# A change to a kernel

A Trainium2 kernel in raw Bass. Each change is traced through the code before it is run; then its result is given, and at the end why.

## The inputs

From the reference program:

~~~python
kernel_name = 'mk_gnn_resnorm_d4_gnn_r8_d339b7'
~~~

The reference program's inputs, by name, type and shape:

~~~text
x: float32 [6250, 128]
src: int32 [106250]
dst: int32 [106250]
edge_type_4: int32 [106250]
edge_weight1: float32 [106250, 1]
node_type_3: int32 [6250]
L0_gnn_W: float32 [128, 128]
L0_gnn_W_self: float32 [128, 128]
L0_gnn_a_in: float32 [4, 64]
L0_gnn_a_out: float32 [4, 64]
L0_gnn_bias: float32 [128]
L0_gnn_ln_gamma: float32 [128]
L0_gnn_ln_beta: float32 [128]
L1_gnn_W_in: float32 [3, 128, 128]
L1_gnn_b_in: float32 [3, 128]
L1_gnn_Wk: float32 [2, 3, 128, 128]
L1_gnn_bk: float32 [2, 3, 128]
L1_gnn_Wq: float32 [2, 3, 128, 128]
L1_gnn_bq: float32 [2, 3, 128]
L1_gnn_Wv: float32 [2, 3, 128, 128]
L1_gnn_bv: float32 [2, 3, 128]
L1_gnn_Wa: float32 [2, 3, 128, 128]
L1_gnn_ba: float32 [2, 3, 128]
L1_gnn_a_rel: float32 [2, 4, 4, 32, 32]
L1_gnn_m_rel: float32 [2, 4, 4, 32, 32]
L1_gnn_mu: float32 [2, 4, 4]
L1_gnn_skip: float32 [2, 3]
L2_gnn_W: float32 [128, 128]
L2_gnn_b: float32 [128]
L3_gnn_edge_w: float32 [1, 128]
L3_gnn_edge_b: float32 [128]
L3_gnn_w1: float32 [128, 128]
L3_gnn_b1: float32 [128]
L3_gnn_w2: float32 [128, 128]
L3_gnn_b2: float32 [128]
L3_gnn_res_w: float32 [128, 128]
L3_gnn_res_b: float32 [128]
L3_gnn_eps: float32 [1]
L3_gnn_gamma: float32 [128]
L3_gnn_beta: float32 [128]
~~~

## The kernel

This version passes the check below. Parts that the changes do not touch are left out, as marked.

~~~python
from contextlib import ExitStack
import concourse.bass as bass
from concourse import mybir
P = 128
N = 6250
E = 106250
D = 128
H = 4
HD = D // H
R = 4
T = 3
NB = -(-N // P)
NP = NB * P
EC = -(-E // (P * 16)) * 16
NT = 880
# ... lines 16 to 26 left out
AX = mybir.AxisListType
# ... lines 28 to 32 left out
class Space:
    def __init__(self, nc, tag):
        self.nc, self.tag, self.ctx, self.sems = nc, tag, ExitStack(), []
# ... lines 36 to 47 left out
    def sem(self, name):
        self.sems.append(self.nc.alloc_semaphore(f"{self.tag}_{name}"))
        return self.sems[-1]
    def block(self):
        return self.ctx.enter_context(self.nc.Block())
class Passed:
    def __init__(self, pool, sem):
        self.pool, self.sem = pool, sem
    def __call__(self):
        self.pool.sem_inc(self.sem, 1)
class Chain:
    def __init__(self, eng, sem):
        self.eng, self.sem, self.n = eng, sem, 0
    def __call__(self, ins):
        self.n += 1
        ins.then_inc(self.sem, 1)
        self.eng.wait_ge(self.sem, self.n)
def pairs(eng, count, chunk):
    for b in (0, 1):
        chunk(b, 0, b, True)
# ... lines 68 to 81 stand in the diff
    leads = [lead for _, lead in stages]
    first, last = -max(leads), n - min(leads)
    begin = (2 - min(leads) + 1) // 2
    end = max((n - max(leads)) // 2, begin)
    def step(s, i, b):
        for stage, lead in stages:
            if not isinstance(s, int) or 0 <= s + lead < n:
                stage(s + lead, i + (b + lead) // 2, (b + lead) % 2)
    for t in range(first, 2 * begin):
        step(t, t // 2, t % 2)
    if end > begin:
        with eng.Fori(begin, end) as i:
            for b in (0, 1):
                step(i * 2 + b, i, b)
    for t in range(2 * end, last):
        step(t, t // 2, t % 2)
# ... lines 98 to 101 left out
def cols3(ap):
    return ap.rearrange("p (a b) -> p a b", b=1)
def load_inputs(nc, g, a):
    with Space(nc, "ld") as s:
        loaded, made, chain, cast = s.sem("loaded"), s.sem("made"), s.sem("chain"), s.sem("cast")
# ... lines 107 to 110 left out
        full = E // EC
        block = s.block()
        @block.sync
        def _(sp):
            sp.wait_ge(chain, 3)
            sp.dma_start(g.X[:, 0:NB - 1, :], a.x[0:(NB - 1) * P, :].rearrange("(n p) w -> p n w", p=P)).then_inc(loaded, 16)
            sp.dma_start(g.X[0:N - (NB - 1) * P, NB - 1, :], a.x[(NB - 1) * P:N, :]).then_inc(loaded, 16)
            for k, src in enumerate((a.src, a.dst, a.edge_type)):
                sp.dma_start(keys[0:full, k, :], src[0:full * EC].rearrange("(p c) -> p c", c=EC)).then_inc(loaded, 16)
                sp.dma_start(keys[full:full + 1, k, 0:E - full * EC],
                             src[full * EC:E].rearrange("(p c) -> p c", p=1)).then_inc(loaded, 16)
            w = a.edge_weight.rearrange("e o -> (e o)")
            sp.dma_start(g.EW[0:full, :], w[0:full * EC].rearrange("(p c) -> p c", c=EC)).then_inc(loaded, 16)
            sp.dma_start(g.EW[full:full + 1, 0:E - full * EC],
                         w[full * EC:E].rearrange("(p c) -> p c", p=1)).then_inc(loaded, 16)
# ... lines 126 to 131 left out
        def _(pool):
            pool.memset(g.ident[:, :], 0.0).then_inc(made, 1)
            pool.iota(g.iota[:, :], pattern=[[1, P]], base=0, channel_multiplier=0,
                      allow_small_or_imprecise_dtypes=True).then_inc(made, 1)
            pool.memset(g.before[:, :], 1.0).then_inc(made, 1)
            pool.wait_ge(made, 3)
            pool.affine_select(out=g.ident[:, :], in_=g.ident[:, :], compare_op=ALU.not_equal, fill=1.0,
                               base=0, pattern=[[-1, P]], channel_multiplier=1).then_inc(made, 1)
            pool.affine_select(out=g.before[:, :], in_=g.before[:, :], compare_op=ALU.is_gt, fill=0.0,
                               base=0, pattern=[[1, P]], channel_multiplier=-1).then_inc(made, 1)
        @block.vector
        def _(v):
# ... lines 144 to 147 left out
            v.memset(g.X[:, :, :], 0.0)
# ... lines 149 to 151 left out
            v.wait_ge(made, 5)
# ... lines 153 to 164 left out
def count_keys(nc, g, k, tag):
    with Space(nc, tag) as s:
        staged, hot, counted = s.sem("staged"), s.sem("hot"), s.sem("counted")
        chain, summed, made = s.sem("chain"), s.sem("summed"), s.sem("made")
# ... lines 169 to 177 left out
        first = s.sb("first", [NB, NT])
        full = s.sb("full", [NB, NT])
# ... lines 180 to 186 left out
        def _(pool):
            pool.iota(first[:, :], pattern=[[P, NT]], base=0, channel_multiplier=0,
                      allow_small_or_imprecise_dtypes=True).then_inc(made, 1)
        @block.vector
        def _(v):
# ... lines 192 to 214 left out
            link(v.tensor_reduce(endc[:, :], diag[:, :], AX.X, ALU.add))
            v.wait_ge(made, 1)
            v.tensor_scalar(full[:, :], first[:, :], endc[:, 0:1], None, ALU.is_ge).then_inc(summed, 1)
# ... lines 218 to 227 left out
        def _(pe):
# ... lines 229 to 243 left out
            for q in (0, 1):
                pe.matmul(pn[:, q, 0:HT], g.ones[0:NB, :], full[:, q * HT:(q + 1) * HT],
                          start=True, stop=True).then_inc(summed, 1)
def place_edges(nc, g, k, slots, tag):
    with Space(nc, tag) as s:
        staged, hot, turned, copied_b = s.sem("staged"), s.sem("hot"), s.sem("turned"), s.sem("copied_b")
# ... lines 250 to 261 left out
        before = s.sb("before", [P, CH, P])
# ... lines 263 to 283 left out
        def _(v):
# ... lines 285 to 291 left out
            def stage(c, i, b):
                move(v, dig[:, b, :, :], g.DIG[:, k, ds(c * CH, CH), :]).then_inc(staged, 1)
            def one_hots(c, i, b):
                v.wait_ge(staged, c + 1)
                if old(c):
# ... lines 297 to 315 left out
            def finish(c, i, b):
# ... lines 317 to 319 left out
                if old(c):
# ... lines 321 to 324 left out
                v.tensor_reduce(pos[:, b, :], hits[:, b, :, :], AX.X, ALU.add).then_inc(ranked, 1)
# ... lines 326 to 336 left out
            pipeline(v, 2 * EI, (finish, -1), (one_hots, 1), (keep_earlier, 0), (count_up, 0), (stage, 2))
        @block.tensor
        def _(pe):
            def turn_and_tally(c, i, b):
                pe.wait_ge(hot, c + 1)
                if old(c, 1):
# ... lines 343 to 347 left out
                if old(c):
# ... lines 349 to 353 left out
            def equal_digits(c, i, b):
                pe.wait_ge(copied_b, c + 1)
                if old(c, 1):
# ... lines 357 to 360 left out
            def find(c, i, b):
# ... lines 362 to 364 left out
                if old(c):
# ... lines 366 to 372 left out
            pipeline(pe, 2 * EI, (turn_and_tally, 1), (find, 0), (equal_digits, 1))
        @block.scalar
        def _(act):
            def chunk(c, i, b, first):
# ... lines 377 to 379 left out
                act.activation(otb[:, b, :, :], pt[:, 0, :, :], ACT.Copy).then_inc(copied_b, 1)
                act.activation(otf[:, b, :, :], pt[:, 0, :, :], ACT.Copy).then_inc(copied_f, 1)
# ... lines 382 to 398 left out
def slot_tables(nc, g, k, slots, flags, tag):
    with Space(nc, tag) as s:
        loaded, chain, turned, back, out = s.sem("loaded"), s.sem("chain"), s.sem("turned"), s.sem("back"), s.sem("out")
        copied = s.sem("copied")
# ... lines 403 to 418 left out
        def _(v):
# ... lines 420 to 429 left out
            if k == 1:
                v.scalar_tensor_tensor(out=g.KVROW[:, 0:NT], in0=r[:, :, 0], scalar=float(R), in1=r[:, :, 2],
# ... lines 432 to 435 left out
            link(v.tensor_copy(local4[:, :].rearrange("p (t h) -> p t h", h=H),
                               cols3(g.LOCAL[:, k, :]).to_broadcast([P, NTP, H])))
            v.wait_ge(copied, TB // 4)
# ... lines 439 to 449 left out
            for m in range(TB // 4):
                v.wait_ge(back, 2 + m)
                o = pt[:, m % 2, :].rearrange("p (t h) -> p t h", h=H)
                v.tensor_copy(g.LAST[:, k, m * P:(m + 1) * P], o[:, :, 0]).then_inc(copied, 1)
        @block.scalar
        def _(act):
            for m in range(TB // 4):
                act.wait_ge(turned, m + 1)
                act.activation(xl[:, m * 512:(m + 1) * 512], pt[:, m % 2, :], ACT.Copy).then_inc(copied, 1)
        @block.tensor
        def _(pe):
            pe.wait_ge(chain, 5)
            for m in range(TB // 4):
                if m >= 2:
                    pe.wait_ge(copied, m - 1)
# ... lines 465 to 469 left out
            for m in range(TB // 4):
                pe.wait_ge(copied, TB // 4 if m < 2 else TB // 4 + m - 1)
# ... lines 472 to 475 left out
def edge_logits(nc, g, k, table, width, rowidx, node, nw, score, voff, stash, tag):
    with Space(nc, tag) as s:
        index_ok, gathered = s.sem("index_ok"), [s.sem(f"gathered{b}") for b in (0, 1)]
        stored = [s.sem(f"stored{b}") for b in (0, 1)]
        staged, hot, turned, copied, spread = (s.sem(x) for x in ("staged", "hot", "turned", "copied", "spread"))
# ... lines 481 to 495 left out
        def _(pool):
            passed = Passed(pool, waited)
            def chunk(c, i, b, first):
                pool.wait_ge(index_ok, c + 1)
                if not first:
                    pool.wait_ge(logit, c - 1)
                    pool.wait_ge(stored[b], i * 16)
# ... lines 503 to 509 left out
        def _(sp):
            def chunk(c, i, b, first):
                sp.wait_ge(gathered[b], i * (16 * CH) + 16 * CH)
                sp.dma_start(stash[ds(c, 1), :, :].rearrange("o p (j w) -> (o p) j w", j=CH),
                             G[:, b, :, voff:voff + D]).then_inc(stored[b], 16)
            pairs(sp, NI, chunk)
            for b in (0, 1):
                sp.wait_ge(stored[b], NI * 16)
        @block.scalar
        def _(act):
            def index(c, i, b):
                if old(c):
                    act.wait_ge(gathered[b], i * (16 * CH))
                act.activation(idx[:, b, :], rowidx[:, ds(c * CH, CH)], ACT.Copy).then_inc(index_ok, 1)
            def copy(c, i, b):
                act.wait_ge(turned, c + 1)
                if old(c):
                    act.wait_ge(spread, c - 1)
                act.activation(OT[:, b, :, :], pt[:, b, :, :], ACT.Copy).then_inc(copied, 1)
            pipeline(act, 2 * NI, (copy, 0), (index, 2))
        @block.vector
        def _(v):
            def stage(c, i, b):
                move(v, loc[:, b, :], g.LOCAL[:, k, ds(c * CH, CH)]).then_inc(staged, 1)
            def one_hots(c, i, b):
                v.wait_ge(staged, c + 1)
                if old(c):
# ... lines 537 to 541 left out
            def logits(c, i, b):
                v.wait_ge(spread, c + 1)
# ... lines 544 to 550 left out
                else:
                    v.tensor_tensor(prod[:, :, :], pe_x[:, b, :, :], sc, ALU.mult).then_inc(raw, 1)
                    v.wait_ge(raw, c + 1)
                    v.tensor_reduce(red[:, b, :, :], prod[:, :, :].rearrange("p j (h d) -> p j h d", h=H),
                                    AX.X, ALU.add).then_inc(kinked, 1)
                v.wait_ge(kinked, c + 1)
                v.tensor_tensor(g.LG[:, ds(c * CH, CH), :], red[:, b, :, :],
                                cols3(neg[:, b, :]).to_broadcast([P, CH, H]), ALU.add).then_inc(logit, 1)
            pipeline(v, 2 * NI, (one_hots, 1), (logits, 0), (stage, 2))
        @block.tensor
        def _(pe):
            def turn(c, i, b):
                pe.wait_ge(hot, c + 1)
                if old(c):
                    pe.wait_ge(copied, c - 1)
                for j in range(CH):
                    last = pe.transpose(pt[:, b, j, :], O[:, b, j, :], g.ident_b[:, :])
                last.then_inc(turned, 1)
            def to_edges(c, i, b):
# ... lines 570 to 572 left out
                pe.wait_ge(copied, c + 1)
                if old(c):
# ... lines 575 to 577 left out
                last.then_inc(spread, 1)
            pipeline(pe, 2 * NI, (turn, 1), (to_edges, 0))
def segment_max(nc, g, k, flags, tag):
    with Space(nc, tag) as s:
        loaded, turned, copied, scanned, back, taken = (s.sem(x) for x in ("loaded", "turned", "copied", "scanned", "back", "taken"))
# ... lines 583 to 600 left out
        def _(act):
            for m in range(M4):
                act.wait_ge(turned, m + 1)
                act.activation(xt[:, m * 512:(m + 1) * 512], pt[:, m % 2, :], ACT.Copy).then_inc(copied, 1)
            for m in range(M4):
                act.wait_ge(back, m + 1)
                act.activation(fw[:, m * P:(m + 1) * P, 0:H],
                               pt[:, m % 2, :].rearrange("p (t h) -> p t h", h=H), ACT.Copy).then_inc(taken, 1)
        @block.vector
        def _(v):
            v.memset(fw[:, :, H:H + 1], 1.0).then_inc(init, 1)
            v.wait_ge(loaded, 16)
            v.wait_ge(copied, M4)
# ... lines 614 to 616 left out
            def stage(c, i, b):
                move(v, loc[:, b, :], g.LAST[:, k, ds(c * CH, CH)]).then_inc(staged, 1)
            def one_hots(c, i, b):
                v.wait_ge(staged, c + 1)
                if old(c):
# ... lines 622 to 630 left out
            pipeline(v, 2 * NI, (one_hots, 1), (keep, 0), (stage, 2))
# ... lines 632 to 634 left out
            link(v.tensor_tensor(mt[:, :, 0:H], mt[:, :, 0:H],
                                 mt[:, :, H:H + 1].to_broadcast([P, NT, H]), ALU.add))
# ... lines 637 to 644 left out
        def _(pe):
            for m in range(M4):
                if m >= 2:
                    pe.wait_ge(copied, m - 1)
# ... lines 649 to 671 left out
def edge_sums(nc, g, k, stash, tag):
    with Space(nc, tag) as s:
        arrived = [s.sem(f"arrived{b}") for b in (0, 1)]
        staged, hot, turned, copied, spread, wide = (s.sem(x) for x in ("staged", "hot", "turned", "copied", "spread", "wide"))
# ... lines 676 to 691 left out
        def _(sp):
            def load(c, i, b):
                if old(c):
# ... lines 695 to 697 left out
            pipeline(sp, NC, (load, 0))
        @block.scalar
        def _(act):
            def copies(c, i, b):
                if old(c):
                    act.wait_ge(spread, c - 1)
                act.activation(mx[:, b, :, :], g.MX[:, ds(c * CH, CH), :], ACT.Copy).then_inc(mx_ok, 1)
                act.wait_ge(turned, c + 1)
                act.activation(OT[:, b, :, :], pt[:, 0, :, :], ACT.Copy).then_inc(copied, 1)
                if old(c):
                    act.wait_ge(summed, (c - 1) * CH)
                act.activation(O[:, b, :, :], OB[:, b, :, :], ACT.Copy).then_inc(wide, 1)
# ... lines 710 to 712 left out
            pipeline(act, NC, (copies, 0), (power, 0))
        @block.vector
        def _(v):
            v.memset(g.ACC[:, :, :], 0.0).then_inc(init, 1)
            v.wait_ge(init, 1)
            def stage(c, i, b):
                move(v, loc[:, b, :], g.LOCAL[:, k, ds(c * CH, CH)]).then_inc(staged, 1)
            def one_hots(c, i, b):
                v.wait_ge(staged, c + 1)
                if old(c):
# ... lines 723 to 727 left out
            def shift(c, i, b):
                v.wait_ge(spread, c + 1)
                if old(c):
# ... lines 731 to 733 left out
            def weigh_and_add(c, i, b, weigh=True):
                if old(c, 1):
# ... lines 736 to 738 left out
                if weigh:
                    v.wait_ge(arrived[b], i * 16 + 16)
                    v.wait_ge(powered, c + 1)
                    if old(c):
                        v.wait_ge(summed, (c - 1) * CH)
                for j in range(CH):
                    if weigh:
                        v.tensor_tensor(WV[:, b, j, 0:D].rearrange("p (h d) -> p h d", h=H),
                                        V[:, b, j, :].rearrange("p (h d) -> p h d", h=H),
                                        WV[:, b, j, D:D + H].rearrange("p (h o) -> p h o", o=1).to_broadcast([P, H, HD]),
                                        ALU.mult).then_inc(weighted, 1)
                    if old(c, 1):
                        if j % 3 == 0:
                            v.wait_ge(summed, (c - 1) * CH + min(j + 3, CH))
                        if old(c, 2) or j:
# ... lines 754 to 756 left out
            pipeline(v, NC, (weigh_and_add, 0), (shift, 1), (one_hots, 2), (stage, 3))
# ... lines 758 to 760 left out
        def _(pe):
            def turn(c, i, b):
                pe.wait_ge(hot, c + 1)
                if old(c, 1):
                    pe.wait_ge(copied, c)
                for j in range(CH):
                    last = pe.transpose(pt[:, 0, j, :], OB[:, b, j, :], g.ident_b[:, :])
                last.then_inc(turned, 1)
            def to_edges(c, i, b):
                pe.wait_ge(copied, c + 1)
                pe.wait_ge(mx_ok, c + 1)
                if old(c, 1):
# ... lines 773 to 775 left out
                last.then_inc(spread, 1)
            def sums(c, i, b):
                pe.wait_ge(wide, c + 1)
                for j in range(CH):
                    if old(c) and j % 3 == 0:
# ... lines 781 to 783 left out
            pipeline(pe, NC, (turn, 1), (to_edges, 1), (sums, 0))
def plain_sums(nc, g, table, weight, tag):
    w = D + 2 if weight else D
    with Space(nc, tag) as s:
# ... lines 788 to 811 left out
        def _(act):
            def chunk(c, i, b, first):
                if not first:
                    act.wait_ge(gathered[b], i * (16 * CH))
                act.activation(idx[:, b, :], g.OTHER[:, k, ds(c * CH, CH)], ACT.Copy).then_inc(index_ok, 1)
                if weight:
                    if not first:
                        act.wait_ge(summed, c - 1)
                    act.activation(G[:, b, :, D:D + 2], cols3(g.WEIGHT[:, ds(c * CH, CH)]).to_broadcast([P, CH, 2]),
                                   ACT.Copy).then_inc(put, 1)
# ... lines 822 to 866 left out
def attention_tables(nc, g, a, table, tag):
    with Space(nc, tag) as s:
        loaded, cleared = s.sem("loaded"), s.sem("cleared")
        held, turned, copied, made, scored, evac, packed = (s.sem(x) for x in (
            "held", "turned", "copied", "made", "scored", "evac", "packed"))
# ... lines 872 to 876 left out
        row = s.sb("row", [P, 2, W0])
# ... lines 878 to 880 left out
        stored = [s.sem(f"stored{b}") for b in (0, 1)]
        block = s.block()
        @block.sync
        def _(sp):
            sp.wait_ge(cleared, 1)
            with nc.allow_non_contiguous_dma(reason="attention vectors into a block diagonal, once"):
                for v_, vec in enumerate((a.a_in, a.a_out)):
                    for h in range(H):
                        for half in (0, 1):
                            col = (half * 2 + v_) * H + h
                            sp.dma_start(A[h * HD:(h + 1) * HD, col:col + 1],
# ... lines 892 to 941 stand in the diff
        w = s.sb("w", [P, T, D])
        bias = s.sb("bias", [T, D])
        tm = s.sb("tm", [P, 2, T])
        xm = s.sb("xm", [P, 2, T, D])
        xt = s.sb("xt", [P, 2, T, P])
        mt = s.sb("mt", [T, 2, P])
        tms = s.sem("tms")
        pt = s.ps("pt", [P, 2, 512])
        pb = s.ps("pb", [P, 2, 512])
        block = s.block()
        @block.sync
        def _(sp):
# ... lines 954 to 1001 stand in the diff
        mu = s.sb("mu", [P, R * H])
        tm = s.sb("tm", [P, 2, T])
        xm = s.sb("xm", [P, 2, T, D])
        xt = s.sb("xt", [P, 2, T, P])
        mt = s.sb("mt", [T, 2, P])
        kv = s.sb("kv", [P, 2, 2, P])
        row = s.sb("row", [P, 2, R, 2 * D])
        pt = s.ps("pt", [P, 2, 512])
        pb = s.ps("pb", [P, 2, 512])
        pk = s.ps("pk", [P, 4, 512])
        stored = [s.sem(f"stored{b}") for b in (0, 1)]
        block = s.block()
        @block.sync
        def _(sp):
            for m, (Wm, Bm) in enumerate(((a.Wk, a.bk), (a.Wv, a.bv), (a.Wq, a.bq))):
                sp.dma_start(w[:, m, :, :], Wm[l].rearrange("t i o -> i t o")).then_inc(loaded, 16)
                sp.dma_start(bias[:, m, :], Bm[l]).then_inc(loaded, 16)
            sp.dma_start(mu[:, :], a.mu[l].rearrange("(o r) h -> o (r h)", o=1).to_broadcast([P, R * H])).then_inc(loaded, 16)
            sp.wait_ge(cleared, 1)
            for m, rel in enumerate((a.a_rel, a.m_rel)):
# ... lines 1022 to 1032 stand in the diff
        def _(v):
            v.memset(bd[:, :, :, :], 0.0).then_inc(cleared, 1)
            v.wait_ge(loaded, 16 * 15)
            v.tensor_scalar(mu[:, :], mu[:, :], float(HD) ** -0.5, None, ALU.mult).then_inc(scaled, 1)
# ... lines 1037 to 1087 stand in the diff
                    o = pb[:, b, m * P:(m + 1) * P]
                    for t in range(T):
                        pe.matmul(o, w[:, m, t, :], xt[:, b, t, :], start=(t == 0), stop=False)
                    pe.matmul(o, bias[:, m, :], mt[:, b, :], start=False, stop=True)
                o = pb[:, b, 2 * P:2 * P + D]
# ... lines 1093 to 1122 stand in the diff
        self.chain, self.ask, self.ans = s.sem("chain"), s.sem("ask"), s.sem("ans")
        self.loaded = s.sem("loaded")
        self.jobs = []
    def run(self, loads, body, stores=()):
        s = self.s
        block = s.block()
        stored = s.sem("stored")
        count = {}
# ... lines 1131 to 1135 left out
        def _(v):
# ... lines 1137 to 1143 left out
            count["n"] = link.n
        @block.scalar
        def _(act):
# ... lines 1147 to 1149 left out
            if stores:
                act.wait_ge(self.chain, count["n"])
                for dst, src in stores:
                    act.dma_start(dst, src).then_inc(stored, 16)
                act.wait_ge(stored, 16 * len(stores))
def norm_rows(v, link, fn, buf, sq, st):
    full = [P, NB, D]
    link(v.tensor_reduce(st[:, 0, :], buf, AX.X, ALU.add))
    link(v.tensor_scalar(st[:, 0, :], st[:, 0, :], -1.0 / D, None, ALU.mult))
    link(v.tensor_tensor(buf, buf, cols3(st[:, 0, :]).to_broadcast(full), ALU.add))
    link(v.tensor_tensor(sq, buf, buf, ALU.mult))
    link(v.tensor_reduce(st[:, 1, :], sq, AX.X, ALU.add))
    link(v.tensor_scalar(st[:, 1, :], st[:, 1, :], 1.0 / D, 1e-5, ALU.mult, ALU.add))
    fn(lambda act: act.activation(st[:, 2, :], st[:, 1, :], ACT.Sqrt))
    link(v.reciprocal(st[:, 2, :], st[:, 2, :]))
    link(v.tensor_tensor(buf, buf, cols3(st[:, 2, :]).to_broadcast(full), ALU.mult))
def row_of(ap):
    return ap.rearrange("(o d) -> o d", o=1).to_broadcast([P, D])
def by_tile(row):
    return row.rearrange("p (o d) -> p o d", o=1).to_broadcast([P, NB, D])
def attention_mean(v, link, g, eps, rec, dst):
    link(v.tensor_scalar(rec, g.ACC[:, :, D:D + H], eps, None, ALU.add))
    link(v.reciprocal(rec, rec))
    for h in range(H):
        last = v.tensor_tensor(dst[:, :, h * HD:(h + 1) * HD], g.ACC[:, :, h * HD:(h + 1) * HD],
                               rec[:, :, h:h + 1].to_broadcast([P, NB, HD]), ALU.mult)
    link(last)
def add_direction(nc, g, tag):
    with Space(nc, tag) as s:
        rec = s.sb("rec", [P, NB, H])
        sq = s.sb("sq", [P, NB, D])
        def body(v, link, fn):
            attention_mean(v, link, g, 1e-8, rec[:, :, :], sq)
            link(v.tensor_tensor(g.HH[:, :, :], g.HH[:, :, :], sq[:, :, :], ALU.add))
        Wide(nc, g, s).run([], body)
def close_l0(nc, g, a, tag):
    with Space(nc, tag) as s:
        sq = s.sb("sq", [P, NB, D])
        st = s.sb("st", [P, 3, NB])
        par = s.sb("par", [P, 3, D])
        def body(v, link, fn):
            hh = g.HH[:, :, :]
            link(v.tensor_tensor(hh, hh, by_tile(par[:, 0, :]), ALU.add))
            norm_rows(v, link, fn, hh, sq[:, :, :], st)
            link(v.tensor_tensor(hh, hh, by_tile(par[:, 1, :]), ALU.mult))
            link(v.tensor_tensor(hh, hh, by_tile(par[:, 2, :]), ALU.add))
            link(v.tensor_tensor(g.X[:, :, :], g.X[:, :, :], hh, ALU.add))
            norm_rows(v, link, fn, g.X[:, :, :], sq[:, :, :], st)
        Wide(nc, g, s).run([(par[:, 0, :], row_of(a.bias)), (par[:, 1, :], row_of(a.ln_gamma)),
                            (par[:, 2, :], row_of(a.ln_beta))], body)
def gelu_mean(nc, g, tag):
    c = 0.7978845608028654
    with Space(nc, tag) as s:
        rec = s.sb("rec", [P, NB, H])
        sq = s.sb("sq", [P, NB, D])
        def body(v, link, fn):
            x = g.ACC[:, :, 0:D]
            attention_mean(v, link, g, 1e-16, rec[:, :, :], g.ACC)
            link(v.tensor_tensor(sq[:, :, :], x, x, ALU.mult))
            link(v.tensor_scalar(sq[:, :, :], sq[:, :, :], 0.044715, 1.0, ALU.mult, ALU.add))
            link(v.tensor_tensor(sq[:, :, :], sq[:, :, :], x, ALU.mult))
            link(v.tensor_scalar(sq[:, :, :], sq[:, :, :], -2.0 * c, 80.0, ALU.mult, ALU.min))
            fn(lambda act: act.activation(sq[:, :, :], sq[:, :, :], ACT.Exp))
            link(v.tensor_scalar(sq[:, :, :], sq[:, :, :], 1.0, None, ALU.add))
            link(v.reciprocal(sq[:, :, :], sq[:, :, :]))
            link(v.tensor_tensor(x, x, sq[:, :, :], ALU.mult))
        Wide(nc, g, s).run([], body)
def blend_skip(nc, g, a, l, last_layer, tag):
    with Space(nc, tag) as s:
        sk = s.sb("sk", [P, T])
        gate = s.sb("gate", [P, 2, NB])
        sq = s.sb("sq", [P, NB, D])
        st = s.sb("st", [P, 3, NB])
        def body(v, link, fn):
# ... lines 1224 to 1226 left out
            link(v.reciprocal(sk[:, :], sk[:, :]))
# ... lines 1228 to 1232 left out
            link(v.tensor_tensor(sq[:, :, :], g.ACC[:, :, 0:D], cols3(gate[:, 0, :]).to_broadcast([P, NB, D]), ALU.mult))
            link(v.tensor_tensor(g.HH[:, :, :], g.HH[:, :, :], cols3(gate[:, 1, :]).to_broadcast([P, NB, D]), ALU.mult))
            link(v.tensor_tensor(g.HH[:, :, :], g.HH[:, :, :], sq[:, :, :], ALU.add))
            if last_layer:
                link(v.tensor_tensor(g.X[:, :, :], g.X[:, :, :], g.HH[:, :, :], ALU.add))
                norm_rows(v, link, fn, g.X[:, :, :], sq[:, :, :], st)
        Wide(nc, g, s).run([(sk[:, :], a.skip[l].rearrange("(o t) -> o t", o=1).to_broadcast([P, T]))], body)
def gcn_table(nc, g, a, table, tag):
    with Space(nc, tag) as s:
        loaded, root, chain, held, turned, copied, made, packed, staged = (s.sem(x) for x in (
            "loaded", "root", "chain", "held", "turned", "copied", "made", "packed", "staged"))
# ... lines 1244 to 1246 left out
        row = s.sb("row", [P, 2, D])
        dv = s.sb("dv", [P, 2, 1])
        pt = s.ps("pt", [P, 2, 512])
        pb = s.ps("pb", [P, 2, 512])
        stored = [s.sem(f"stored{b}") for b in (0, 1)]
        block = s.block()
# ... lines 1253 to 1262 stand in the diff
        def _(v):
            link = Chain(v, chain)
# ... lines 1265 to 1303 stand in the diff
        st = s.sb("st", [P, 3, NB])
        par = s.sb("par", [P, D])
        def body(v, link, fn):
            x, y = g.X[:, :, :], sq[:, :, :]
            link(v.tensor_tensor(y, g.ACC[:, :, 0:D], cols3(g.DINV[:, :]).to_broadcast([P, NB, D]), ALU.mult))
# ... lines 1309 to 1312 left out
            norm_rows(v, link, fn, x, y, st)
            link(v.memset(g.ACC[:, :, :], 0.0))
        Wide(nc, g, s).run([(par[:, :], row_of(a.b2g))], body, [(rows(table), g.X[:, :, :])])
def gine_input(nc, g, a, tag):
    with Space(nc, tag) as s:
        sq = s.sb("sq", [P, NB, D])
# ... lines 1319 to 1322 left out
        def body(v, link, fn):
            full = [P, NB, D]
            y, hh = sq[:, :, :], g.HH[:, :, :]
            cnt = g.CNT[:, 1, :]
            link(v.tensor_tensor(y, g.ACC[:, :, D:D + 1].to_broadcast(full), by_tile(ew[:, :]), ALU.mult))
            link(v.tensor_tensor(hh, g.ACC[:, :, 0:D], y, ALU.add))
            link(v.tensor_tensor(y, cols3(cnt).to_broadcast(full), by_tile(eb[:, :]), ALU.mult))
            link(v.tensor_tensor(hh, hh, y, ALU.add))
            link(v.tensor_scalar(cn[:, :], cnt, 1.0, None, ALU.max))
            link(v.reciprocal(cn[:, :], cn[:, :]))
            link(v.tensor_tensor(hh, hh, cols3(cn[:, :]).to_broadcast(full), ALU.mult))
            link(v.tensor_scalar(ep[:, :], ep[:, :], 1.0, None, ALU.add))
            link(v.tensor_scalar(y, g.X[:, :, :], ep[:, 0:1], None, ALU.mult))
            link(v.tensor_tensor(hh, hh, y, ALU.add))
        Wide(nc, g, s).run([(ew[:, :], a.edge_w.to_broadcast([P, D])), (eb[:, :], row_of(a.edge_b)),
# ... lines 1338 to 1345 stand in the diff
        xs = s.sb("xs", [P, 2, 2, D])
        xt = s.sb("xt", [P, 2, 2, P])
        zt = s.sb("zt", [P, 2, P])
        pt = s.ps("pt", [P, 2, 512])
        pz = s.ps("pz", [P, 2, 512])
# ... lines 1351 to 1354 left out
            with nc.allow_non_contiguous_dma(reason="one bias word a partition, once"):
                load_rows(sp, loaded, [(w[:, 0, :], a.w1), (w[:, 1, :], a.w2), (w[:, 2, :], a.res_w),
                                       (b1[:, :], a.b1.rearrange("(d o) -> d o", o=1)),
                                       (b2[:, 0, :], a.b2.rearrange("(o d) -> o d", o=1)),
                                       (b2[:, 1, :], a.res_b.rearrange("(o d) -> o d", o=1))])
# ... lines 1360 to 1406 stand in the diff
        sq = s.sb("sq", [P, NB, D])
        st = s.sb("st", [P, 3, NB])
        valid = s.sb("valid", [P, NB])
        part = s.sb("part", [P, D])
        stat = s.sb("stat", [P, 2, D])
# ... lines 1412 to 1416 left out
        def _(pool):
            pool.iota(valid[:, :], pattern=[[P, NB]], base=0, channel_multiplier=1,
                      allow_small_or_imprecise_dtypes=True).then_inc(made, 1)
        @block.vector
        def _(v):
            link = Chain(v, chain)
            hh, y = g.HH[:, :, :], sq[:, :, :]
            v.wait_ge(made, 1)
            v.wait_ge(loaded, 32)
            link(v.tensor_scalar(valid[:, :], valid[:, :], float(N), None, ALU.is_lt))
            def mean_of(src, dst):
                link(v.tensor_reduce(part[:, :], src.rearrange("p n d -> p d n"), AX.X, ALU.add))
# ... lines 1429 to 1434 left out
            mask = cols3(valid[:, :]).to_broadcast([P, NB, D])
            link(v.tensor_tensor(hh, hh, mask, ALU.mult))
# ... lines 1437 to 1439 left out
            link(v.tensor_tensor(y, y, mask, ALU.mult))
# ... lines 1441 to 1443 left out
            link(v.reciprocal(stat[:, 1, :], stat[:, 1, :]))
# ... lines 1445 to 1447 left out
            link(v.scalar_tensor_tensor(out=g.X[:, :, :], in0=hh, scalar=0.0, in1=g.X[:, :, :], op0=ALU.max, op1=ALU.add))
            norm_rows(v, link, fn, g.X[:, :, :], y, st)
# ... lines 1450 to 1461 left out
        def _(sp):
# ... lines 1463 to 1465 left out
            sp.dma_start(out[0:(NB - 1) * P, :].rearrange("(n p) w -> p n w", p=P), g.X[:, 0:NB - 1, :]).then_inc(stored, 16)
            sp.dma_start(out[(NB - 1) * P:N, :], g.X[0:N - (NB - 1) * P, NB - 1, :]).then_inc(stored, 16)
            sp.wait_ge(stored, 32)
            sp.wait_ge(loaded, 32)
class Args:
    pass
def gnn_kernel(nc, a, out):
    g = Args()
    with ExitStack() as ctx:
# ... lines 1475 to 1478 left out
        g.X = sb("X", [P, NB, D])
# ... lines 1480 to 1483 left out
        g.before = sb("before", [P, P])
# ... lines 1485 to 1501 left out
        table1 = dram("table1", (NP, R, 2 * D))
# ... lines 1503 to 1541 left out
        typed_product(nc, g, a.W_in, a.b_in, g.X, g.HH, "l1i")
# ... lines 1543 to 1594 left out
~~~

## The check

Each version is built for the chip and then run in the instruction-level simulator with its race detector on. The run must end, and the outputs must be finite and agree with the reference within bounds. A version can fail by a data race, a semaphore race, a deadlock, NaN or inf, wrong values, a read of memory that it has not written, or a refusal by the build. The simulator fills memory that was never written with NaN and refuses most reads of bytes that still belong to an earlier tile.

## Change 1, to the kernel above

~~~diff
--- before.py
+++ after.py
@@ -68,14 +68,6 @@
     with eng.Fori(1, count) as i:
         for b in (0, 1):
             chunk(i * 2 + b, i, b, False)
-def tiles(eng, count, tile):
-    for b in (0, 1):
-        tile(b, 0, b, True)
-    with eng.Fori(1, count // 2) as i:
-        for b in (0, 1):
-            tile(i * 2 + b, i, b, False)
-    if count % 2:
-        tile(count - 1, count // 2, 0, False)
 def old(c, by=2):
     return not isinstance(c, int) or c >= by
 def pipeline(eng, n, *stages):
@@ -892,50 +884,54 @@
                                          vec[h:h + 1, half * HD:(half + 1) * HD].rearrange("o d -> d o")).then_inc(loaded, 16)
             sp.dma_start(W[:, 0, :], a.W).then_inc(loaded, 16)
             sp.dma_start(W[:, 1, :], a.W_self).then_inc(loaded, 16)
-            def tile(n, i, b, first):
+            def store(n, i, b):
                 sp.wait_ge(packed, n + 1)
                 sp.dma_start(table[ds(n * P, P), :], row[:, b, :]).then_inc(stored[b], 16)
-            tiles(sp, NB, tile)
+            pipeline(sp, NB, (store, 0))
             sp.wait_ge(stored[0], 16 * (NB - NB // 2))
             sp.wait_ge(stored[1], 16 * (NB // 2))
         @block.vector
         def _(v):
             v.memset(A[:, :], 0.0).then_inc(cleared, 1)
-            def tile(n, i, b, first):
-                if not first:
+            def hold(n, i, b):
+                if old(n):
                     v.wait_ge(turned, n - 1)
                 move(v, xs[:, b, :], g.X[:, ds(n, 1), :]).then_inc(held, 1)
+            def pack(n, i, b):
                 v.wait_ge(scored, n + 1)
-                if not first:
+                if old(n):
                     v.wait_ge(stored[b], i * 16)
                 v.tensor_copy(row[:, b, 0:D], pb[:, b, P:P + D])
                 move(v, g.HH[:, ds(n, 1), :], pb[:, b, P + D:P + 2 * D])
                 move(v, g.NS[:, ds(n, 1), :], pc[:, b, 2 * H:4 * H])
                 v.tensor_copy(row[:, b, D:D + 2 * H], pc[:, b, 0:2 * H]).then_inc(packed, 1)
-            tiles(v, NB, tile)
+            pipeline(v, NB, (pack, 0), (hold, 3))
         @block.scalar
         def _(act):
-            def tile(n, i, b, first):
+            def copy(n, i, b):
                 act.wait_ge(turned, n + 1)
                 act.activation(xt[:, b, :], pt[:, b, 0:P], ACT.Copy).then_inc(copied, 1)
+            def keep_projected(n, i, b):
                 act.wait_ge(made, n + 1)
                 act.activation(ht[:, b, :], pb[:, b, 0:P], ACT.Copy).then_inc(evac, 1)
-            tiles(act, NB, tile)
+            pipeline(act, NB, (keep_projected, 1), (copy, 2))
         @block.tensor
         def _(pe):
             pe.wait_ge(loaded, 16 * 18)
-            def tile(n, i, b, first):
+            def turn(n, i, b):
                 pe.wait_ge(held, n + 1)
                 pe.transpose(pt[:, b, 0:P], xs[:, b, :], g.ident[:, :]).then_inc(turned, 1)
+            def products(n, i, b):
                 pe.wait_ge(copied, n + 1)
-                if not first:
+                if old(n):
                     pe.wait_ge(packed, n - 1)
                 pe.matmul(pb[:, b, 0:P], W[:, 0, :], xt[:, b, :], start=True, stop=True)
                 pe.matmul(pb[:, b, P:P + 2 * D], xt[:, b, :], W[:, :, :].rearrange("p a d -> p (a d)"),
                           start=True, stop=True).then_inc(made, 1)
+            def scores(n, i, b):
                 pe.wait_ge(evac, n + 1)
                 pe.matmul(pc[:, b, 0:4 * H], ht[:, b, :], A[:, :], start=True, stop=True).then_inc(scored, 1)
-            tiles(pe, NB, tile)
+            pipeline(pe, NB, (products, 1), (scores, 0), (turn, 2))
 def typed_product(nc, g, W, B, src, dst, tag):
     with Space(nc, tag) as s:
         loaded, masked, turned, copied, made, stored = (s.sem(x) for x in ("loaded", "masked", "turned", "copied", "made", "stored"))
@@ -954,48 +950,53 @@
             load_rows(sp, loaded, [(w[:, :, :], W.rearrange("t i o -> i t o")), (bias[:, :], B)])
         @block.vector
         def _(v):
-            def tile(n, i, b, first):
-                if not first:
+            def stage(n, i, b):
+                if old(n):
                     v.wait_ge(turned, n - 1)
                 move(v, tm[:, b, :], g.TM[:, ds(n, 1), :]).then_inc(tms, 1)
+            def mask(n, i, b):
                 v.wait_ge(tms, n + 1)
+                if old(n):
+                    v.wait_ge(turned, n - 1)
                 for t in range(T):
                     last = v.tensor_scalar(xm[:, b, t, :], src[:, ds(n, 1), 0:D], tm[:, b, t:t + 1], None, ALU.mult)
                 last.then_inc(masked, 1)
+            def store(n, i, b):
                 v.wait_ge(made, n + 1)
                 move(v, dst[:, ds(n, 1), 0:D], pb[:, b, 0:D]).then_inc(stored, 1)
-            tiles(v, NB, tile)
+            pipeline(v, NB, (mask, 1), (store, 0), (stage, 2))
         @block.scalar
         def _(act):
-            def tile(n, i, b, first):
+            def copy(n, i, b):
                 act.wait_ge(turned, n + 1)
-                if not first:
+                if old(n):
                     act.wait_ge(made, n - 1)
                 act.activation(xt[:, b, :, :].rearrange("p t n -> p (t n)"), pt[:, b, 0:T * P], ACT.Copy)
                 act.activation(mt[:, b, :], pt[0:T, b, T * P:(T + 1) * P], ACT.Copy).then_inc(copied, 1)
-            tiles(act, NB, tile)
+            pipeline(act, NB, (copy, 0))
         @block.tensor
         def _(pe):
             pe.wait_ge(loaded, 32)
-            def tile(n, i, b, first):
+            def turn(n, i, b):
                 pe.wait_ge(masked, n + 1)
-                if not first:
+                if old(n):
                     pe.wait_ge(copied, n - 1)
                 for t in range(T):
                     pe.transpose(pt[:, b, t * P:(t + 1) * P], xm[:, b, t, :], g.ident[:, :])
                 pe.transpose(pt[0:T, b, T * P:(T + 1) * P], tm[:, b, :], g.ident[:, :]).then_inc(turned, 1)
+            def products(n, i, b):
                 pe.wait_ge(copied, n + 1)
-                if not first:
+                if old(n):
                     pe.wait_ge(stored, n - 1)
                 for t in range(T):
                     pe.matmul(pb[:, b, 0:D], xt[:, b, t, :], w[:, t, :], start=(t == 0), stop=False)
                 pe.matmul(pb[:, b, 0:D], mt[:, b, :], bias[:, :], start=False, stop=True).then_inc(made, 1)
-            tiles(pe, NB, tile)
+            pipeline(pe, NB, (turn, 1), (products, 0))
 def hgt_tables(nc, g, a, l, table, tag):
     with Space(nc, tag) as s:
         loaded, cleared, scaled = s.sem("loaded"), s.sem("cleared"), s.sem("scaled")
-        masked, turned, copied, made, evac, spread, packed, tms, qdone = (s.sem(x) for x in (
-            "masked", "turned", "copied", "made", "evac", "spread", "packed", "tms", "qdone"))
+        masked, turned, copied, made, evac, spread, packed_k, packed_v, tms, qdone = (s.sem(x) for x in (
+            "masked", "turned", "copied", "made", "evac", "spread", "packed_k", "packed_v", "tms", "qdone"))
         w = s.sb("w", [P, 3, T, D])
         bias = s.sb("bias", [T, 3, D])
         bd = s.sb("bd", [P, 2, R, D])
@@ -1022,11 +1023,12 @@
                 for h in range(H):
                     sp.dma_start(bd[h * HD:(h + 1) * HD, m, :, h * HD:(h + 1) * HD],
                                  rel[l, :, h].rearrange("r d e -> d r e")).then_inc(loaded, 16)
-            def tile(n, i, b, first):
-                sp.wait_ge(packed, 2 * n + 2)
+            def store(n, i, b):
+                sp.wait_ge(packed_k, n + 1)
+                sp.wait_ge(packed_v, n + 1)
                 sp.dma_start(table[ds(n * P, P), :, :].rearrange("p r w -> p (r w)"),
                              row[:, b, :, :].rearrange("p r w -> p (r w)")).then_inc(stored[b], 16)
-            tiles(sp, NB, tile)
+            pipeline(sp, NB, (store, 0))
             sp.wait_ge(stored[0], 16 * (NB - NB // 2))
             sp.wait_ge(stored[1], 16 * (NB // 2))
         @block.vector
@@ -1037,51 +1039,58 @@
             v.wait_ge(scaled, 1)
             flat = bd[:, 0, :, :].rearrange("p r (h e) -> p (r h) e", h=H)
             v.tensor_tensor(flat, flat, cols3(mu[:, :]).to_broadcast([P, R * H, HD]), ALU.mult).then_inc(scaled, 1)
-            def tile(n, i, b, first):
-                if not first:
+            def stage(n, i, b):
+                if old(n):
                     v.wait_ge(turned, n - 1)
                 move(v, tm[:, b, :], g.TM[:, ds(n, 1), :]).then_inc(tms, 1)
+            def mask(n, i, b):
                 v.wait_ge(tms, n + 1)
+                if old(n):
+                    v.wait_ge(turned, n - 1)
                 for t in range(T):
                     last = v.tensor_scalar(xm[:, b, t, :], g.HH[:, ds(n, 1), :], tm[:, b, t:t + 1], None, ALU.mult)
                 last.then_inc(masked, 1)
+            def pack_keys(n, i, b):
                 v.wait_ge(spread, n + 1)
-                if not first:
+                if old(n):
                     v.wait_ge(stored[b], i * 16)
-                v.tensor_copy(row[:, b, :, 0:D], pk[:, 2 * b, :].rearrange("p (r w) -> p r w", r=R)).then_inc(packed, 1)
-            tiles(v, NB, tile)
+                v.tensor_copy(row[:, b, :, 0:D], pk[:, 2 * b, :].rearrange("p (r w) -> p r w", r=R)).then_inc(packed_k, 1)
+            pipeline(v, NB, (mask, 2), (pack_keys, 0), (stage, 3))
         @block.scalar
         def _(act):
-            def tile(n, i, b, first):
+            def copy(n, i, b):
                 act.wait_ge(turned, n + 1)
-                if not first:
+                if old(n):
                     act.wait_ge(made, n - 1)
                 act.activation(xt[:, b, :, :].rearrange("p t n -> p (t n)"), pt[:, b, 0:T * P], ACT.Copy)
                 act.activation(mt[:, b, :], pt[0:T, b, T * P:(T + 1) * P], ACT.Copy).then_inc(copied, 1)
+            def keep_projected(n, i, b):
                 act.wait_ge(made, n + 1)
-                if not first:
+                if old(n):
                     act.wait_ge(spread, n - 1)
                 act.activation(kv[:, b, :, :].rearrange("p m n -> p (m n)"), pb[:, b, 0:2 * P], ACT.Copy).then_inc(evac, 1)
                 act.activation(g.QQ[:, ds(n, 1), :], pb[:, b, 2 * P:2 * P + D], ACT.Copy).then_inc(qdone, 1)
+            def pack_values(n, i, b):
                 act.wait_ge(spread, n + 1)
-                if not first:
+                if old(n):
                     act.wait_ge(stored[b], i * 16)
                 act.activation(row[:, b, :, D:2 * D], pk[:, 2 * b + 1, :].rearrange("p (r w) -> p r w", r=R),
-                               ACT.Copy).then_inc(packed, 1)
-            tiles(act, NB, tile)
+                               ACT.Copy).then_inc(packed_v, 1)
+            pipeline(act, NB, (keep_projected, 1), (pack_values, 0), (copy, 2))
         @block.tensor
         def _(pe):
             pe.wait_ge(loaded, 16 * 15)
             pe.wait_ge(scaled, 2)
-            def tile(n, i, b, first):
+            def turn(n, i, b):
                 pe.wait_ge(masked, n + 1)
-                if not first:
+                if old(n):
                     pe.wait_ge(copied, n - 1)
                 for t in range(T):
                     pe.transpose(pt[:, b, t * P:(t + 1) * P], xm[:, b, t, :], g.ident[:, :])
                 pe.transpose(pt[0:T, b, T * P:(T + 1) * P], tm[:, b, :], g.ident[:, :]).then_inc(turned, 1)
+            def project(n, i, b):
                 pe.wait_ge(copied, n + 1)
-                if not first:
+                if old(n):
                     pe.wait_ge(qdone, n - 1)
                     pe.wait_ge(evac, n - 1)
                 for m in (0, 1):
@@ -1093,30 +1102,16 @@
                 for t in range(T):
                     pe.matmul(o, xt[:, b, t, :], w[:, 2, t, :], start=(t == 0), stop=False)
                 pe.matmul(o, mt[:, b, :], bias[:, 2, :], start=False, stop=True).then_inc(made, 1)
+            def relate(n, i, b):
                 pe.wait_ge(evac, n + 1)
-                if not first:
-                    pe.wait_ge(packed, 2 * n - 2)
+                if old(n):
+                    pe.wait_ge(packed_k, n - 1)
+                    pe.wait_ge(packed_v, n - 1)
                 for m in (0, 1):
                     last = pe.matmul(pk[:, 2 * b + m, :], kv[:, b, m, :],
                                      bd[:, m, :, :].rearrange("p r d -> p (r d)"), start=True, stop=True)
                 last.then_inc(spread, 1)
-            tiles(pe, NB, tile)
-class Rows:
-    def __init__(self, v, act, g, s):
-        self.v, self.act, self.g = v, act, g
-        self.s = s
-def layer_norm(link, v, buf, sq, st, eps_ap, act_ask, wait_act):
-    full = [P, NB, D]
-    link(v.tensor_reduce(st[:, 0, :], buf, AX.X, ALU.add))
-    link(v.tensor_scalar(st[:, 0, :], st[:, 0, :], -1.0 / D, None, ALU.mult))
-    link(v.tensor_tensor(buf, buf, cols3(st[:, 0, :]).to_broadcast(full), ALU.add))
-    link(v.tensor_tensor(sq, buf, buf, ALU.mult))
-    link(v.tensor_reduce(st[:, 1, :], sq, AX.X, ALU.add))
-    link(v.tensor_scalar(st[:, 1, :], st[:, 1, :], 1.0 / D, 1e-5, ALU.mult, ALU.add))
-    act_ask()
-    wait_act()
-    link(v.reciprocal(st[:, 2, :], st[:, 2, :]))
-    link(v.tensor_tensor(buf, buf, cols3(st[:, 2, :]).to_broadcast(full), ALU.mult))
+            pipeline(pe, NB, (project, 1), (relate, 0), (turn, 2))
 class Wide:
     def __init__(self, nc, g, s):
         self.nc, self.g, self.s = nc, g, s
@@ -1253,10 +1248,10 @@
         @block.sync
         def _(sp):
             sp.dma_start(W[:, :], a.W2).then_inc(loaded, 16)
-            def tile(n, i, b, first):
+            def store(n, i, b):
                 sp.wait_ge(packed, n + 1)
                 sp.dma_start(table[ds(n * P, P), :], row[:, b, :]).then_inc(stored[b], 16)
-            tiles(sp, NB, tile)
+            pipeline(sp, NB, (store, 0))
             sp.wait_ge(stored[0], 16 * (NB - NB // 2))
             sp.wait_ge(stored[1], 16 * (NB // 2))
         @block.vector
@@ -1265,39 +1260,46 @@
             link(v.tensor_scalar(g.DINV[:, :], g.CNT[:, 1, :], 1.0, None, ALU.add))
             v.wait_ge(root, 1)
             link(v.reciprocal(g.DINV[:, :], g.DINV[:, :]))
-            def tile(n, i, b, first):
-                if not first:
+            def hold(n, i, b):
+                if old(n):
                     v.wait_ge(turned, n - 1)
                 move(v, xs[:, b, :], g.X[:, ds(n, 1), :]).then_inc(held, 1)
+            def stage(n, i, b):
+                if old(n):
+                    v.wait_ge(packed, n - 1)
                 move(v, dv[:, b, :], g.DINV[:, ds(n, 1)]).then_inc(staged, 1)
+            def pack(n, i, b):
                 v.wait_ge(staged, n + 1)
                 v.wait_ge(made, n + 1)
-                if not first:
+                if old(n):
                     v.wait_ge(stored[b], i * 16)
                 v.tensor_scalar(g.ACC[:, ds(n, 1), 0:D], pb[:, b, 0:D], dv[:, b, :], None, ALU.mult)
                 v.tensor_scalar(row[:, b, :], pb[:, b, 0:D], dv[:, b, :], None, ALU.mult).then_inc(packed, 1)
-            tiles(v, NB, tile)
+            pipeline(v, NB, (stage, 1), (pack, 0), (hold, 3))
         @block.scalar
         def _(act):
             act.wait_ge(chain, 1)
             act.activation(g.DINV[:, :], g.DINV[:, :], ACT.Sqrt).then_inc(root, 1)
-            def tile(n, i, b, first):
+            def copy(n, i, b):
                 act.wait_ge(turned, n + 1)
-                if not first:
+                if old(n):
                     act.wait_ge(made, n - 1)
                 act.activation(xt[:, b, :], pt[:, b, 0:P], ACT.Copy).then_inc(copied, 1)
-            tiles(act, NB, tile)
+            pipeline(act, NB, (copy, 0))
         @block.tensor
         def _(pe):
             pe.wait_ge(loaded, 16)
-            def tile(n, i, b, first):
+            def turn(n, i, b):
                 pe.wait_ge(held, n + 1)
+                if old(n):
+                    pe.wait_ge(copied, n - 1)
                 pe.transpose(pt[:, b, 0:P], xs[:, b, :], g.ident[:, :]).then_inc(turned, 1)
+            def product(n, i, b):
                 pe.wait_ge(copied, n + 1)
-                if not first:
+                if old(n):
                     pe.wait_ge(packed, n - 1)
                 pe.matmul(pb[:, b, 0:D], xt[:, b, :], W[:, :], start=True, stop=True).then_inc(made, 1)
-            tiles(pe, NB, tile)
+            pipeline(pe, NB, (turn, 1), (product, 0))
 def close_l2(nc, g, a, table, tag):
     with Space(nc, tag) as s:
         sq = s.sb("sq", [P, NB, D])
@@ -1338,8 +1340,8 @@
                             (ep[:, :], a.eps.rearrange("(o d) -> o d", o=1).to_broadcast([P, 1]))], body)
 def gine_mlp(nc, g, a, tag):
     with Space(nc, tag) as s:
-        loaded, held, turned, copied, made, relu, out, stored, b12 = (s.sem(x) for x in (
-            "loaded", "held", "turned", "copied", "made", "relu", "out", "stored", "b12"))
+        loaded, held, turned, copied, made, relu, out, stored = (s.sem(x) for x in (
+            "loaded", "held", "turned", "copied", "made", "relu", "out", "stored"))
         w = s.sb("w", [P, 3, D])
         b1 = s.sb("b1", [P, 1])
         b2 = s.sb("b2", [1, 2, D])
@@ -1360,47 +1362,51 @@
         @block.vector
         def _(v):
             v.wait_ge(loaded, 96)
-            def tile(n, i, b, first):
-                if not first:
+            def hold(n, i, b):
+                if old(n):
                     v.wait_ge(turned, n - 1)
                 move(v, xs[:, b, 0, :], g.HH[:, ds(n, 1), :])
                 move(v, xs[:, b, 1, :], g.X[:, ds(n, 1), :]).then_inc(held, 1)
+            def store(n, i, b):
                 v.wait_ge(out, n + 1)
                 move(v, g.HH[:, ds(n, 1), :], po[:, b, 0:D]).then_inc(stored, 1)
-            tiles(v, NB, tile)
+            pipeline(v, NB, (store, 0), (hold, 3))
         @block.scalar
         def _(act):
             act.wait_ge(loaded, 96)
-            def tile(n, i, b, first):
+            def copy(n, i, b):
                 act.wait_ge(turned, n + 1)
-                if not first:
+                if old(n):
                     act.wait_ge(out, n - 1)
                 act.activation(xt[:, b, :, :].rearrange("p t n -> p (t n)"), pt[:, b, 0:2 * P], ACT.Copy).then_inc(copied, 1)
+            def rectify(n, i, b):
                 act.wait_ge(made, n + 1)
                 act.activation(zt[:, b, :], pz[:, b, 0:P], ACT.Relu, bias=b1[:, 0:1]).then_inc(relu, 1)
-            tiles(act, NB, tile)
+            pipeline(act, NB, (rectify, 1), (copy, 2))
         @block.tensor
         def _(pe):
             pe.wait_ge(loaded, 96)
-            def tile(n, i, b, first):
+            def turn(n, i, b):
                 pe.wait_ge(held, n + 1)
-                if not first:
+                if old(n):
                     pe.wait_ge(copied, n - 1)
                 pe.transpose(pt[:, b, 0:P], xs[:, b, 0, :], g.ident[:, :])
                 pe.transpose(pt[:, b, P:2 * P], xs[:, b, 1, :], g.ident[:, :]).then_inc(turned, 1)
+            def first_layer(n, i, b):
                 pe.wait_ge(copied, n + 1)
-                if not first:
+                if old(n):
                     pe.wait_ge(relu, n - 1)
                 pe.matmul(pz[:, b, 0:P], w[:, 0, :], xt[:, b, 0, :], start=True, stop=True).then_inc(made, 1)
+            def second_layer(n, i, b):
                 pe.wait_ge(relu, n + 1)
-                if not first:
+                if old(n):
                     pe.wait_ge(stored, n - 1)
                 o = po[:, b, 0:D]
                 pe.matmul(o, zt[:, b, :], w[:, 1, :], start=True, stop=False)
                 pe.matmul(o, xt[:, b, 1, :], w[:, 2, :], start=False, stop=False)
                 pe.matmul(o, g.ones[0:1, :], b2[:, 0, :], start=False, stop=False)
                 pe.matmul(o, g.ones[0:1, :], b2[:, 1, :], start=False, stop=True).then_inc(out, 1)
-            tiles(pe, NB, tile)
+            pipeline(pe, NB, (first_layer, 1), (second_layer, 0), (turn, 2))
 def close_l3(nc, g, a, out, tag):
     with Space(nc, tag) as s:
         chain, ask, ans, loaded, stored, made = (s.sem(x) for x in ("chain", "ask", "ans", "loaded", "stored", "made"))
~~~

### Trace

1. Hunks in order.
   - `tiles` is removed; `pipeline` takes its place everywhere.
   - attention_tables: sp `store`; v `(pack, 0), (hold, 3)`; act `(keep_projected, 1), (copy, 2)`; pe `(products, 1), (scores, 0), (turn, 2)`. Buffers xs, pt, xt, pb, ht, pc, row.
   - typed_product: v `(mask, 1), (store, 0), (stage, 2)`; act `(copy, 0)`; pe `(turn, 1), (products, 0)`. Buffers tm, xm, pt, xt, mt, pb.
   - hgt_tables: `packed` becomes `packed_k` and `packed_v`; v `(mask, 2), (pack_keys, 0), (stage, 3)`; act `(keep_projected, 1), (pack_values, 0), (copy, 2)`; pe `(project, 1), (relate, 0), (turn, 2)`.
   - `Rows` and `layer_norm` are removed.
   - gcn_table: v `(stage, 1), (pack, 0), (hold, 3)`; act `(copy, 0)`; pe `(turn, 1), (product, 0)`.
   - gine_mlp: `b12` removed; v `(store, 0), (hold, 3)`; act `(rectify, 1), (copy, 2)`; pe `(first_layer, 1), (second_layer, 0), (turn, 2)`.

2. Trip counts, with NB = 49. For leads (0, 3): first = -3, begin = 1, end = (49-3)//2 = 23, last = 49. The peeled steps run t = -3..1, the loop s = 2..45 (hold reaches 48), the tail t = 46..48 with hold skipped by `0 <= s + lead < n`. For leads (1, 2): first = -2, begin = (2-1+1)//2 = 1, end = 23, last = 48; the loop reaches copy(47), t = 46 gives keep_projected(47) and copy(48), t = 47 gives keep_projected(48). For lead 0: peeled 0, 1, loop 2..47, tail 48. Every tile runs once per stage. In the loop s is at least 2, so `old` being true for a non-int index is right. The i argument, `i + (b + lead) // 2`, equals n//2, so `stored[b], i * 16` counts the earlier stores of that slot.

3. attention_tables, slot reuse. Does `turn` overwrite pt too early, having no wait on copied? Step s on pe runs products(s+1), scores(s), turn(s+2). products(s+1) waits copied >= s+2, so copy(s), the last reader of that pt slot, is done. For turn(2): copied >= 2 was met in step 0. Does `copy` overwrite xt while products(n-2) reads? Act step s runs keep_projected(s+1), which waits made >= s+2, before copy(s+2); products(s) is older on pe than products(s+1), and the skill's TensorE page states that matmuls complete in program order. Closed.

4. ht and pc in the same function: keep_projected(n) has only `act.wait_ge(made, n + 1)`; is scores(n-2) done with ht? products(n) waited packed >= n-1, which pack(n-2) gives after scored >= n-1, so yes. The same wait protects pc[b] and pb[b], since scores(n-2) waited evac >= n-1. For n = 2: packed >= 1, pack(0), scores(0), evac >= 1. The declaration of pc is left out; its slots are addressed as before.

5. Can this pipeline lock? v: hold(0), hold(1), hold(2) after turned 1, then pack(0), hold(3). pe: turn(0); products(0), turn(1); products(1), scores(0), turn(2). act: copy(0); keep_projected(0), copy(1); keep_projected(1), copy(2). products(0) needs copy(0); copy(1) needs turn(1), which follows products(0); products(1) needs copy(1); scores(0) needs keep_projected(0); turn(2) needs hold(2), ahead of pack(0). Next, products(2) needs copied 3 and packed 1, both from step-0 work; turn(3) needs held 4, placed after pack(0) with turned 2. Each need lies in an earlier step or earlier in this one, and a middle trip repeats the pattern.

6. typed_product. stage(n) writes tm[b] after turned >= n-1, so mask(n-2) and the transpose of tm are over. mask(n) repeats that wait for xm. copy(n) waits made n-1 for xt and mt; turn(n) waits copied n-1 for pt; products(n) waits stored n-1 for pb. Order: v stage(0); mask(0), stage(1); mask(1), store(0), stage(2). pe turn(0); turn(1), products(0). turn(1) needs masked 2, and mask(1) precedes the blocking store(0). Then stage(2) has turned 1, mask(2) needs tms 3, turn(2) follows. No cycle. A store of tile s after mask(s+1) touches another tile than any later mask reads, even if a left-out call had src equal to dst.

7. hgt_tables. tm: stage(s+3) reuses the slot of tile s+1, whose mask ran in step s-1 and whose transposes the wait turned >= s+2 covers. kv: keep_projected waits spread n-1, relate(n-2). pb: project waits qdone and evac n-1. pk: relate(n) now waits both packed_k and packed_v >= n-1, so neither half hides the other; formerly one sum 2n-2 served both. row: both packers wait stored[b], and `store` waits both sems at n+1. PSUM: pt 2, pb 2, pk 4 banks make 8; v reads bank 2b and act 2b+1, never the same bank.

8. hgt order: act step 0 is keep_projected(1) (made 2), pack_values(0) (spread 1), copy(2) (turned 3). pe step 0 is project(1) (copied 2, from act step -1), relate(0) (evac 1), turn(2) (masked 3, from v's mask(2) ahead of pack_keys(0)). v's mask(2) needs stage(2), which needed turned 1. pe step 1: project(2) needs copied 3, qdone 1; turn(3) needs masked 4, after stage(3) with turned 2. It advances.

9. gcn_table. The new dv wait: stage(s+1) waits packed >= s, that is pack(s-1), already issued on v, so no self-lock; stage(2) needs packed 1 after pack(0). turn gains copied n-1, needed because turn(s+1) now precedes product(s). hold(3) needs turned 2: turn(1) is in pe step 0, needing only held 2. xt is held by made n-1, pb by packed n-1.

10. gine_mlp. rectify(n) lacks a wait for zt's reader second_layer(n-2). But copy(n) runs one step earlier on act and waits out >= n-1, which second_layer(n-2) posts; for n = 2, copy(2) waits out 1. xt has that same wait, pz has relu n-1, po has stored n-1, pt has copied n-1. HH: hold(n) comes three steps before store(n), and out n+1 lies downstream of it. Start: act step 0 copy(2) needs out 1, second_layer(0) needs relu 1 from rectify(0) in step -1; turn(2) needs held 3, from v's step -1. No cycle.

11. Names: `packed`, `b12`, `Rows` and `layer_norm` have no remaining use in the printed lines; norm_rows serves LayerNorm. Each semaphore waited on in these loops has one incrementing engine, and each stored[b] has one DMA in flight, since row[b] is refilled only after the earlier store landed.

12. Weighing: no fault was found. The riskiest accesses are pt in attention_tables (closed by `pe.wait_ge(copied, n + 1)` in products) and zt in gine_mlp (closed by `act.wait_ge(out, n - 1)` in copy). The forecast is that the version passes, with small doubt left for unseen lines.

Verdict before the run: it passes the check (chance of passing: 91 in 100).

### Result

The version passed the check.

## Why change 1 passed

A near version failed with a data race:

~~~text
RaceCondition: Single-core race (core 0)
WRITE(l2t_dv) without proper synchronization with prior op READ(l2t_dv) which is DVE instruction #33754, but this WRITE is only synchronized with DVE instructions through #33751.
Prior Instruction I-16705 : DVE TensorScalarPtr out=[dt.float32@l2t_row_set:[[256, 128], [1, 128]]] in=[dt.float32@l2t_pb_set:[[1024, 128], [1, 128]], dt.float32@l2t_dv_set:[[2, 128], [1, 1]]] op0=AluOpType.mult reverse0=False op1=AluOpType.bypass reverse1=False apply_transpose=False is_tensor_scalar_addr=False is_scalar_tensor_tensor=False is_tensor_tensor_scan=False negate_second_output=False  update:S[l2t_packed]++1
[cut]
~~~

From that version to this one:

~~~diff
--- before.py
+++ after.py
@@ -1265,4 +1265,7 @@
                     v.wait_ge(turned, n - 1)
                 move(v, xs[:, b, :], g.X[:, ds(n, 1), :]).then_inc(held, 1)
+            def stage(n, i, b):
+                if old(n):
+                    v.wait_ge(packed, n - 1)
                 move(v, dv[:, b, :], g.DINV[:, ds(n, 1)]).then_inc(staged, 1)
             def pack(n, i, b):
@@ -1273,5 +1276,5 @@
                 v.tensor_scalar(g.ACC[:, ds(n, 1), 0:D], pb[:, b, 0:D], dv[:, b, :], None, ALU.mult)
                 v.tensor_scalar(row[:, b, :], pb[:, b, 0:D], dv[:, b, :], None, ALU.mult).then_inc(packed, 1)
-            pipeline(v, NB, (pack, 0), (hold, 2))
+            pipeline(v, NB, (stage, 1), (pack, 0), (hold, 3))
         @block.scalar
         def _(act):
~~~

The passing version runs `pipeline(v, NB, (stage, 1), (pack, 0), (hold, 3))` in gcn_table. The easiest place to break is `dv`, two slots on the Vector engine: `stage(n)` overwrites the slot that `pack(n-2)` reads twice, once for `g.ACC` and once for `row`. Both are Vector instructions, yet program order alone does not satisfy the race detector. The line that closes the pair is `v.wait_ge(packed, n - 1)` in `stage`: `packed` is incremented by the second, last reader of `dv`.

The near version has no such wait. There the `dv` move sits inside `hold` at lead 2, after only `v.wait_ge(turned, n - 1)`. In step s it runs `pack(s)` and then writes `dv` for tile s+2, the same slot. `turned` comes from the transpose of `xs` and says nothing of `pack`.

The message names exactly this: a WRITE of `l2t_dv` against the READ by the `TensorScalarPtr` that writes `l2t_row` and updates `l2t_packed`; the write is synchronized only through #33751, the read is #33754. In the removed `tiles` form, the pack of tile n-1, with its wait `v.wait_ge(staged, n + 1)` for its own tile, stood between the pack of tile n-2 and the next write of the slot; that wait covers the `dv` move of tile n-1, which Vector issues after the pack of tile n-2.

The deciding rule, synchronization even between a Vector read and a later Vector write of the same bytes, comes from the message.

The trace in hindsight. The forecast was right. Step 9 decided it: it found `stage(s+1) waits packed >= s`, that is `pack(s-1)`, the previous user of the slot, and that the wait cannot lock Vector against itself. It did not ask why one engine's own order would be insufficient, which the near run shows. Step 2's loop bounds, step 7's eight banks and the wait values recompute. One reason in step 9 is false: the `copied` wait that `turn` gains is not needed, because `product(s-1)` runs before `turn(s+1)` on pe and already waits for copied >= s, the same value. Step 11's claim about `packed` holds only for hgt_tables, since attention_tables and gcn_table still use a semaphore of that name. Step 4 leaned on the left-out declaration of `pc`, and step 11 spoke only for printed uses. The result settles the doubt about unseen lines for this check in the simulator; a run on a chip is not run.

To carry over. When a loop body is split into stages with different leads, check for each two-slot buffer that the refill is ordered after the slot's last reader by a wait, a chain of waits or, between compute instructions of one engine, an explicit drain, even when reader and refill are on the same engine.
